# A change to a kernel

A Trainium2 kernel in raw Bass. Each change is traced through the code before it is run; then its result is given, and at the end why.

## The inputs

The reference program's inputs, by name, type and shape:

~~~text
x: float32 [4096, 512]
adj: float32 [4096, 4096]
L0_gnn_rel_pair_index: int32 [10000, 2]
L0_gnn_Wq: float32 [512, 512]
L0_gnn_bq: float32 [512]
L0_gnn_Wk: float32 [512, 512]
L0_gnn_bk: float32 [512]
L1_gnn_W: float32 [8, 512, 64]
L1_gnn_a1: float32 [8, 64]
L1_gnn_a2: float32 [8, 64]
L1_gnn_W1: float32 [256, 512]
L1_gnn_b1: float32 [256]
L1_gnn_W2: float32 [128, 256]
L1_gnn_b2: float32 [128]
L1_gnn_W3: float32 [256, 128]
L1_gnn_b3: float32 [256]
L1_gnn_W4: float32 [512, 256]
L1_gnn_b4: float32 [512]
~~~

## The kernel

This version passes the check below. Parts that the changes do not touch are left out, as marked.

~~~python
import concourse.bass as bass
from concourse import mybir
from contextlib import ExitStack
P = 128
N, F, H, DH = 4096, 512, 8, 64
NT, KF = N // P, F // P
RP, RC = 125, 80
RT = -(-RP * RC // P)
LIST = (RT + 1) * P
SEC, SECS = 512, N // 512
DS, NS = 256, N // 256
GT = 4
# ... lines 13 to 19 stand in the diff
CR = 16
DIAG, EPS = 1e-7, 1e-5
SHIFT = 34.0
BIG = 1.0e30
OFF = 16384.0
M1, M2, M3 = 256, 128, 256
f32, f16, i32, u8 = mybir.dt.float32, mybir.dt.float16, mybir.dt.int32, mybir.dt.uint8
ALU = mybir.AluOpType
ACT = mybir.ActivationFunctionType
AX = mybir.AxisListType.X
class Chain:
    def __init__(self, eng, sem, base=0):
        self.eng, self.sem, self.base, self.n = eng, sem, base, 0
    def then(self, ins):
        self.n += 1
        ins.then_inc(self.sem, 1)
        self.eng.wait_ge(self.sem, self.base + self.n)
def tiles_of(ap):
    return ap.rearrange("(t p) f -> p t f", p=P)
def stage(nc, ctx, of):
    sems = []
    def give_back():
        nc.clear_and_free_semaphores(sems)
        nc.all_engine_barrier()
    ctx.callback(give_back)
    def sb(name, shape, dt=f32):
        return ctx.enter_context(nc.sbuf_tensor(f"{of}_{name}", shape, dt))
    def ps(name, shape):
        return ctx.enter_context(nc.psum_tensor(f"{of}_{name}", shape, f32))
    def sem(name):
        sems.append(nc.alloc_semaphore(f"{of}_{name}"))
        return sems[-1]
    return sb, ps, sem
class Kept:
    pass
def make_kept(nc, ctx):
    k = Kept()
    def sb(name, shape, dt=f32):
        return ctx.enter_context(nc.sbuf_tensor(name, shape, dt))
# ... lines 59 to 61 left out
    k.before = sb("before", [P, P])
    k.ones = sb("ones", [P, P])
    k.w = sb("w", [P, KF, F])
    k.wa = sb("wa", [P, KF, 2 * H])
    k.scale = sb("scale", [P, 2])
    k.deg = sb("deg", [P, NT])
    k.nlist = sb("nlist", [P, 1], i32)
# ... lines 69 to 74 stand in the diff
    k.rel_d = dram("rel_d", [N, F])
    k.stats_d = dram("stats_d", [N, SR])
    k.coef_d = dram("coef_d", [N, CR])
    k.list_d = dram("list_d", [LIST, 1])
    k.tot_d = dram("tot_d", [1, P])
    k.x1_d = dram("x1_d", [N, F])
    k.trow_d = dram("trow_d", [H, N])
    k.empty_d = dram("empty_d", [N, 1])
    k.bcol_d = dram("bcol_d", [1, F])
    return k
def split_features(nc, k, ins, xs):
    with ExitStack() as ctx:
        sb, ps, sem = stage(nc, ctx, "split")
# ... lines 88 to 99 left out
        block = ctx.enter_context(nc.Block())
        @block.sync
        def _(sp):
            sp.dma_start(k.w[:, :, :], ins["W"].rearrange("(t p) f -> p t f", p=P)).then_inc(w_in, 16)
            sp.dma_start(a_row[:, 0, :], ins["a1"].broadcast_to([P, F])).then_inc(w_in, 16)
            sp.dma_start(a_row[:, 1, :], ins["a2"].broadcast_to([P, F])).then_inc(w_in, 16)
            for i in range(PIECES):
                sp.dma_start(x_sb[:, CH * i:CH * (i + 1), :],
                             tiles_of(ins["x"])[:, CH * i:CH * (i + 1), :]).then_inc(x_in[i], 16)
            sp.dma_start(k.ident[:, :], ins["ident"]).then_inc(const_in, 16)
            sp.dma_start(k.before[:, :], ins["before"]).then_inc(const_in, 16)
            sp.wait_ge(const_in, 32)
        @block.vector
        def _(dve):
# ... lines 114 to 130 left out
            nc.vector.tensor_reduce(own_max[:, :], part_max[:, :], AX, ALU.max).then_inc(own_ready, 1)
# ... lines 132 to 137 left out
            nc.vector.tensor_scalar(k.scale[:, 1:2].bitcast(i32), exponent[:, :],
                                    float(-(14 << 23)), None, ALU.add).then_inc(scale_ready, 1)
# ... lines 140 to 148 left out
        def _(gp):
            gp.wait_ge(own_ready, 1)
            nc.gpsimd.partition_all_reduce(all_max[:, :], own_max[:, :], P,
                                           bass.bass_isa.ReduceOp.max).then_inc(max_ready, 1)
        @block.scalar
        def _(act):
            act.wait_ge(scale_ready, 1)
            for i in range(PIECES):
                nc.scalar.activation(xs[:, CH * i:CH * (i + 1), 0:F], x_sb[:, CH * i:CH * (i + 1), :], ACT.Copy,
                                     scale=k.scale[:, 0:1]).then_inc(high_ready, 1)
def neighbour_sums(nc, k, ins, xs, key_row):
    with ExitStack() as ctx:
        sb, ps, sem = stage(nc, ctx, "sums")
        R = 4
# ... lines 163 to 168 left out
        blank = sb("blank", [P, LIST // P])
# ... lines 170 to 190 left out
        pool_step, gate, dve_step, keys_ready, sp_gate = sem("pool_step"), sem("gate"), sem("dve_step"), sem("keys_ready"), sem("sp_gate")
        flag_ld, tot_st, tot_ld, list_st, row_ld = (sem("flag_ld"), sem("tot_st"), sem("tot_ld"),
                                                    sem("list_st"), sem("row_ld"))
        block = ctx.enter_context(nc.Block())
        adj_t = tiles_of(ins["adj_t"])
        @block.sync
        def _(sp):
            sp.dma_start(pairs[:, :, :], ins["pairs"].rearrange("(p c) two -> p c two", p=RP)).then_inc(pairs_ld, 16)
            sp.sem_inc(agg_st, 16)
            def load(s, c):
                sp.wait_ge(cast_done, s * PIECES + c + 1)
                sp.sem_inc(sp_gate, 1)
                sp.dma_start(adj_in[:, c % R, :, :],
                             adj_t[:, CH * c:CH * (c + 1), bass.ds(s * SEC, SEC)]).then_inc(adj_ld[c % R], 16)
            def store_sums(s):
                sp.wait_ge(agg_ready, s + 2)
                sp.sem_inc(sp_gate, 1)
                sp.dma_start(tiles_of(k.agg_d)[:, bass.ds(s * 4, 4), :], agg[:, :, :]).then_inc(agg_st, 16)
# ... lines 209 to 216 left out
            sp.dma_start(k.list_d.rearrange("(p c) o -> p (c o)", p=P), blank[:, :]).then_inc(fills, 16)
# ... lines 218 to 227 left out
            sp.wait_ge(agg_st, 16 * (SECS + 1))
        @block.scalar
        def _(act):
            act.sem_inc(cast_done, R)
            with act.Fori(0, SECS) as s:
                for c in range(PIECES):
                    act.wait_ge(adj_ld[c % R], 16 * (2 * s + c // R + 1))
                    act.wait_ge(sums_done, s * PIECES + c + 1)
                    act.wait_ge(marked, s * PIECES + c + 1)
                    nc.scalar.activation(adj16[:, c % R, :, :], adj_in[:, c % R, :, :],
                                         ACT.Copy).then_inc(cast_done, 1)
# ... lines 239 to 285 left out
        def _(gp):
# ... lines 287 to 320 left out
            half = P // 2
# ... lines 322 to 373 left out
    got.earlier, got.count, got.index_f = sb("earlier", [P, P]), sb("count", [P, 1]), sb("index_f", [P, 1])
    return got
def relation_scores(nc, k, ins, key_row, att_all, weight_all):
    with ExitStack() as ctx:
        sb, ps, sem = stage(nc, ctx, "score")
# ... lines 379 to 407 left out
        dve_step, gate, blanks = sem("dve_step"), sem("gate"), sem("blanks")
        LINKS = 24
        block = ctx.enter_context(nc.Block())
        @block.sync
        def _(sp):
            sp.dma_start(wq[:, :, :], tiles_of(ins["wq_t"])).then_inc(w_ld, 16)
            sp.dma_start(wk[:, :, :], tiles_of(ins["wk_t"])).then_inc(w_ld, 16)
            sp.dma_start(bqk[:, 0, :], ins["bq"]).then_inc(w_ld, 16)
            sp.dma_start(bqk[:, 1, :], ins["bk"]).then_inc(w_ld, 16)
            sp.wait_ge(w_ld, 64)
            n = sp.value_load(k.nlist[0:1, 0:1], min_val=0, max_val=RP * RC)
            def tile(t):
                sp.wait_ge(tile_done, t + 1)
                sp.sem_inc(gate, 1)
                sp.dma_start(key_col[:, :], k.list_d[bass.ds(t * P, P), :]).then_inc(key_ld, 16)
            listed_tiles(sp, n, tile)
# ... lines 424 to 505 left out
        def _(act):
            act.wait_ge(blanks, 1)
            n = act.value_load(k.nlist[0:1, 0:1], min_val=0, max_val=RP * RC)
            def tile(t):
                act.wait_ge(turned, t + 1)
                nc.scalar.copy(xt_sub[:, :], ps_xs[:, :]).then_inc(turned_sb, 1)
                nc.scalar.copy(xt_obj[:, :], ps_xo[:, :]).then_inc(turned_sb, 1)
                act.wait_ge(qk_ready, t + 1)
                nc.scalar.copy(q_sb[:, :], ps_q[:, :]).then_inc(q_copied, 1)
                act.wait_ge(drop_ready, t + 1)
                nc.scalar.activation(ex[:, :, :], drop[:, :, :], ACT.Exp).then_inc(ex_ready, 1)
            listed_tiles(act, n, tile)
        @block.gpsimd
        def _(gp):
            gp.sem_inc(tile_done, 1)
            n = gp.value_load(k.nlist[0:1, 0:1], min_val=0, max_val=RP * RC)
            def tile(t):
# ... lines 523 to 531 left out
                gp.indirect_dma_start(k.stats_d, bass.IndirectOffsetOnAxis(ap=first_i[:, 0:1], axis=0), new[:, :],
                                      None, bounds_check=N - 1, oob_is_err=False).then_inc(new_st, 16)
# ... lines 534 to 536 left out
def node_coefficients(nc, k, ins, c_all, cx_all):
    with ExitStack() as ctx:
        sb, ps, sem = stage(nc, ctx, "coef")
# ... lines 540 to 545 left out
        rows = sb("rows", [P, NT, CR])
        diag_bias = sb("diag_bias", [P, 1])
        empty = sb("empty", [P, NT])
        st_ld, loop_ld, rows_st = sem("st_ld"), sem("loop_ld"), sem("rows_st")
        dve_step, ex_ready, bias_ready, rows_ready = sem("dve_step"), sem("ex_ready"), sem("bias_ready"), sem("rows_ready")
        block = ctx.enter_context(nc.Block())
        @block.sync
        def _(sp):
            sp.dma_start(stats[:, :, :], tiles_of(k.stats_d)).then_inc(st_ld, 16)
            sp.dma_start(loop[:, :], ins["adj_diag"]).then_inc(loop_ld, 16)
            sp.wait_ge(rows_ready, 1)
            sp.dma_start(tiles_of(k.coef_d), rows[:, :, :]).then_inc(rows_st, 16)
            sp.dma_start(k.empty_d.rearrange("(t p) o -> p (t o)", p=P), empty[:, :],
                         allow_slow_non_contiguous=True).then_inc(rows_st, 16)
            sp.wait_ge(rows_st, 32)
        @block.scalar
        def _(act):
            act.wait_ge(st_ld, 16)
            act.wait_ge(bias_ready, 1)
            nc.scalar.activation(ex0[:, :, :], stats[:, :, 0:H], ACT.Exp, scale=-1.0)
            nc.scalar.activation(exd[:, :, :], stats[:, :, 0:H], ACT.Exp, scale=-1.0,
                                 bias=diag_bias[:, 0:1]).then_inc(ex_ready, 1)
        @block.vector
        def _(dve):
# ... lines 570 to 583 left out
            nc.vector.tensor_copy(rows[:, :, 0:H], stats[:, :, 0:H]).then_inc(rows_ready, 1)
# ... lines 585 to 591 left out
def relation_values(nc, k, ins, att_all, weight_all):
    with ExitStack() as ctx:
        sb, ps, sem = stage(nc, ctx, "value")
# ... lines 595 to 601 left out
        rise, weight = sb("rise", [P, H]), sb("weight", [P, 1])
# ... lines 603 to 609 left out
        dve_step, gate = sem("dve_step"), sem("gate")
        LINKS = 16
        block = ctx.enter_context(nc.Block())
        @block.sync
        def _(sp):
            n = sp.value_load(k.nlist[0:1, 0:1], min_val=0, max_val=RP * RC)
            def tile(t):
                sp.wait_ge(tile_done, t + 1)
                sp.sem_inc(gate, 1)
                sp.dma_start(key_col[:, :], k.list_d[bass.ds(t * P, P), :]).then_inc(key_ld, 16)
            listed_tiles(sp, n, tile)
# ... lines 621 to 649 left out
        def _(pe):
            n = pe.value_load(k.nlist[0:1, 0:1], min_val=0, max_val=RP * RC)
            def tile(t):
                pe.wait_ge(diag_ready, t + 1)
                nc.tensor.matmul(ps_seg[:, 0:P], k.ones[:, :], diag[:, :], start=True,
                                 stop=True).then_inc(seg_ready, 1)
                pe.wait_ge(value_ready, t + 1)
                nc.tensor.matmul(ps_val[:, :], same[:, :], value[:, :], start=True,
                                 stop=True).then_inc(val_summed, 1)
            listed_tiles(pe, n, tile)
        @block.scalar
        def _(act):
            n = act.value_load(k.nlist[0:1, 0:1], min_val=0, max_val=RP * RC)
            def tile(t):
                act.wait_ge(drop_ready, t + 1)
                nc.scalar.activation(ex[:, :, :], drop[:, :, :], ACT.Exp).then_inc(ex_ready, 1)
            listed_tiles(act, n, tile)
        @block.gpsimd
        def _(gp):
            gp.sem_inc(tile_done, 1)
            n = gp.value_load(k.nlist[0:1, 0:1], min_val=0, max_val=RP * RC)
            def tile(t):
                gp.wait_ge(diag_ready, t + 1)
                gp.sem_inc(gate, 1)
                for rows, table, index in ((coef, k.coef_d, got.sub_i), (x_obj, ins["x"], got.obj_i),
                                           (rel_old, k.rel_d, got.sub_i)):
                    gp.indirect_dma_start(rows[:, :], None, table, bass.IndirectOffsetOnAxis(ap=index[:, 0:1], axis=0),
                                          bounds_check=N - 1, oob_is_err=False).then_inc(gath_ld, 16)
                gp.wait_ge(new_ready, t + 1)
                gp.sem_inc(gate, 1)
                gp.indirect_dma_start(k.rel_d, bass.IndirectOffsetOnAxis(ap=first_i[:, 0:1], axis=0), rel_new[:, :],
                                      None, bounds_check=N - 1, oob_is_err=False).then_inc(new_st, 16)
# ... lines 682 to 684 left out
def source_index(nc, k, ins, ls):
    with ExitStack() as ctx:
        sb, ps, sem = stage(nc, ctx, "index")
        upto = sb("upto", [P, P], f16)
        cum = sb("cum", [NT, NS, P])
        cnt, cnt16 = sb("cnt", [NT, NS]), sb("cnt16", [NT, NS], f16)
        excl = sb("excl", [NT, NS])
        one16 = sb("one16", [NT, P], f16)
# ... lines 693 to 698 stand in the diff
        ps_cum, ps_cnt = ps("ps_cum", [P, NS * P]), ps("ps_cnt", [P, 2, F])
        up_ready, cum_ps, cnt_ready, cnt_ps, sum_ready, diff_ps = (
            sem("up_ready"), sem("cum_ps"), sem("cnt_ready"), sem("cnt_ps"), sem("sum_ready"), sem("diff_ps"))
        iotas, dve_step, const_ld = sem("iotas"), sem("dve_step"), sem("const_ld")
        block = ctx.enter_context(nc.Block())
        @block.gpsimd
        def _(gp):
            nc.gpsimd.iota(slot_i[:, :], [[P, NT]], base=0, channel_multiplier=1)
            nc.gpsimd.iota(row_i[:, :], [[1, N]], base=0, channel_multiplier=0)
            nc.gpsimd.iota(sec_i[:, :], [[1, NS]], base=0, channel_multiplier=0).then_inc(iotas, 1)
        @block.sync
        def _(sp):
            sp.dma_start(ls.differ[:, :], ins["differ"]).then_inc(const_ld, 16)
            sp.dma_start(ls.tile_step[:, :], ins["tile_step"]).then_inc(const_ld, 16)
# ... lines 713 to 718 stand in the diff
                                        start=True, stop=True)
            last.then_inc(cum_ps, 1)
            pe.wait_ge(cnt_ready, 1)
# ... lines 722 to 728 left out
                                        start=True, stop=True)
            last.then_inc(diff_ps, 1)
        @block.vector
# ... lines 732 to 737 stand in the diff
            dve.wait_ge(iotas, 1)
            nc.vector.tensor_copy(ls.slot[:, :], slot_i[:, :])
            nc.vector.tensor_copy(ls.slot_row[:, :], row_i[:, :])
            nc.vector.tensor_copy(ls.sec_no[:, :], sec_i[:, :])
            dve.wait_ge(cum_ps, 1)
# ... lines 743 to 748 stand in the diff
            nc.vector.tensor_tensor(cum[:, :, :], sums, excl[:, :].unsqueeze(2).broadcast_to([NT, NS, P]),
                                    ALU.add).then_inc(sum_ready, 1)
            step.then(nc.vector.tensor_scalar(groups_i[:, :], ps_cnt[:, 1, 0:NS], float(GT * P - 1), None, ALU.add))
            step.then(nc.vector.tensor_single_scalar(groups_i[:, :], groups_i[:, :], (GT * P).bit_length() - 1,
                                                     ALU.arith_shift_right))
            step.then(nc.vector.tensor_scalar(groups_f[:, :], groups_i[:, :], float(MG), None, ALU.max))
# ... lines 755 to 771 left out
def section_groups(eng, k, s, group):
    both = eng.value_load(k.groups[0:1, bass.ds(s, 1)], min_val=MG, max_val=(NS - 1) * NT // GT * PACK + NT // GT)
    n = eng.snap(both % PACK, min_val=MG, max_val=NT // GT)
    first = eng.snap(both // PACK, min_val=0, max_val=(NS - 1) * NT // GT)
    for q in range(MG):
        group(q, first + q)
    with eng.If(n > MG):
        with eng.Fori(MG, NT // GT) as q:
            with eng.If(n > q):
                group(q, first + q)
def source_lists(nc, k, ls):
    with ExitStack() as ctx:
        sb, ps, sem = stage(nc, ctx, "list")
# ... lines 785 to 789 left out
        ones_ready, dve_step, gate = sem("ones_ready"), sem("dve_step"), sem("gate")
        found_kept = sem("found_kept")
        block = ctx.enter_context(nc.Block())
        @block.sync
        def _(sp):
            sp.wait_ge(k.rows_st, 16 * PIECES)
        @block.scalar
        def _(act):
            with act.Fori(0, NS) as s:
                def begin(q, g):
                    for b in range(GT):
                        act.wait_ge(chosen, GT * g + b + 1)
                        act.sem_inc(gate, 1)
                        nc.scalar.activation(begun[0:NT, b, :], ls.slot_row[:, bass.ds(q * GT * P + b * P, P)],
                                             ACT.Sign, bias=ls.lead[:, bass.ds(s, 1)]).then_inc(begun_ready, 1)
                section_groups(act, k, s, begin)
        @block.tensor
        def _(pe):
            pe.sem_inc(chosen, GT)
            pe.wait_ge(ones_ready, 1)
            with pe.Fori(0, NS) as s:
                def choose(q, g):
                    for b in range(GT):
                        pe.wait_ge(begun_ready, GT * g + b + 1)
                        pe.wait_ge(counted, GT * g + b + 1)
                        pe.sem_inc(gate, 1)
# ... lines 816 to 820 left out
        def _(dve):
            nc.vector.memset(begun[NT:TR, :, :], 1.0).then_inc(ones_ready, 1)
            dve.sem_inc(counted, GT)
            dve.sem_inc(found_kept, 1)
            with dve.Fori(0, NS) as s:
                def count(q, g):
                    dve.wait_ge(found_kept, g + 1)
                    for b in range(GT):
                        m = q * GT + b
                        dve.wait_ge(chosen, GT * g + b + 1 + GT)
# ... lines 831 to 834 left out
                    dve.wait_ge(dve_step, GT * (g + 1))
# ... lines 836 to 838 left out
def list_rows(nc, k, ls):
    with ExitStack() as ctx:
        sb, ps, sem = stage(nc, ctx, "rows")
        dve_step = sem("dve_step")
        block = ctx.enter_context(nc.Block())
        @block.vector
        def _(dve):
            step = Chain(dve, dve_step)
            step.then(nc.vector.tensor_tensor(ls.node[:, :, :], ls.node[:, :, :], ls.tile_node[:, :, :], ALU.add))
            nc.vector.tensor_copy(k.index[:, :, :, 0], ls.node[:, :, :])
            step.then(nc.vector.scalar_tensor_tensor(ls.node[:, :, :], ls.node[:, :, :], float(NS),
                                                     ls.sec_no[:, :].unsqueeze(2).broadcast_to([P, NS, NT]),
                                                     ALU.mult, ALU.add))
            nc.vector.tensor_scalar(k.index[:, :, :, 1], ls.node[:, :, :], float(N * NS - 1), None, ALU.min)
# ... lines 853 to 866 left out
def project_nodes(nc, k, ins, c_all, cx_all, row_all, sd_all, s_row, x_sum):
    with ExitStack() as ctx:
        sb, ps, sem = stage(nc, ctx, "node")
# ... lines 870 to 883 left out
        turned, turned_sb, projected, copied = sem("turned"), sem("turned_sb"), sem("projected"), sem("copied")
        dve_step, gate, pool_step = sem("dve_step"), sem("gate"), sem("pool_step")
        moments_ready, rstd_ready = sem("moments_ready"), sem("rstd_ready")
        LINKS = 3
        block = ctx.enter_context(nc.Block())
        @block.sync
        def _(sp):
            sp.sem_inc(x1_st[0], 16)
            sp.sem_inc(x1_st[1], 16)
            def load(t, b):
                sp.wait_ge(parts_used, t + 1)
                sp.sem_inc(gate, 1)
                for i, table in enumerate((k.agg_d, ins["x"], k.rel_d)):
                    sp.dma_start(parts[:, b, i, :], table[bass.ds(t * P, P), :]).then_inc(part_ld[b], 16)
            def store(t, b):
                sp.wait_ge(x1_ready, t + 1)
                sp.sem_inc(gate, 1)
                sp.dma_start(k.x1_d[bass.ds(t * P, P), :], x1[:, b, :]).then_inc(x1_st[b], 16)
# ... lines 902 to 912 left out
        def _(dve):
            dve.sem_inc(parts_used, 2)
            with dve.Fori(0, NT // 2) as pair:
                for b in range(2):
                    t = 2 * pair + b
                    step = Chain(dve, dve_step, t * LINKS)
                    dve.wait_ge(part_ld[b], 48 * (pair + 1))
# ... lines 920 to 929 left out
                    dve.wait_ge(x1_st[b], 16 * (pair + 1))
# ... lines 931 to 936 left out
        def _(gp):
            gp.sem_inc(x1_summed, 2)
            nc.gpsimd.memset(minus_half[:, :], -0.5)
            nc.gpsimd.memset(x_sum[:, :], 0.0).then_inc(pool_step, 1)
            gp.wait_ge(pool_step, 1)
            with gp.Fori(0, NT // 2) as pair:
                for b in range(2):
                    t = 2 * pair + b
                    gp.wait_ge(moments_ready, t + 1)
                    gp.sem_inc(gate, 1)
                    nc.gpsimd.tensor_scalar(rstd[:, b:b + 1], moments[:, b, 1:2], EPS, None,
                                            ALU.add).then_inc(pool_step, 1)
                    gp.wait_ge(pool_step, t + 2)
# ... lines 950 to 955 left out
        def _(pe):
# ... lines 957 to 963 left out
            def project(t, b):
                pe.wait_ge(turned_sb, t + 1)
                pe.wait_ge(copied, t + 1)
# ... lines 967 to 974 left out
            with pe.Fori(0, NT // 2 - 1) as pair:
                turn(2 * pair + 1, 1)
                project(2 * pair, 0)
                turn(2 * pair + 2, 0)
                project(2 * pair + 1, 1)
# ... lines 980 to 983 left out
        def _(act):
            act.sem_inc(copied, 2)
            def keep_turned(t, b):
                act.wait_ge(turned, t + 3)
# ... lines 988 to 994 stand in the diff
            keep_turned(0, 0)
            with act.Fori(0, NT // 2 - 1) as pair:
                keep_turned(2 * pair + 1, 1)
                keep_projected(2 * pair, 0)
                keep_turned(2 * pair + 2, 0)
                keep_projected(2 * pair + 1, 1)
# ... lines 1001 to 1003 left out
def attention_factors(nc, k, row_all, sd_all, s_row, x_sum, wh_sum):
    with ExitStack() as ctx:
        sb, ps, sem = stage(nc, ctx, "fact")
        d_own, d_max, d_col = sb("d_own", [P, H]), sb("d_max", [P, H]), sb("d_col", [H, 1])
        d_off = sb("d_off", [P, NT, H])
# ... lines 1009 to 1022 left out
        block = ctx.enter_context(nc.Block())
        @block.vector
        def _(dve):
# ... lines 1026 to 1028 left out
            nc.vector.tensor_reduce(d_own[:, :], sd_all[:, :, H:2 * H].rearrange("p t h -> p h t"), AX,
# ... lines 1030 to 1033 left out
            nc.vector.tensor_tensor(d_off[:, :, :], sd_all[:, :, H:2 * H],
                                    d_max[:, :].unsqueeze(1).broadcast_to([P, NT, H]),
                                    ALU.subtract).then_inc(off_ready, 1)
            dve.wait_ge(col_ready, 1)
            step.then(nc.vector.tensor_copy(d_col[:, :], ps_small[0:H, 0:1]))
            nc.vector.tensor_scalar(t_row[:, :], s_row[:, :], d_col[:, 0:1], 0.0, ALU.add,
                                    ALU.max).then_inc(z_ready, 1)
# ... lines 1041 to 1049 stand in the diff
                    v_fac[:, t:t + CH, :].unsqueeze(3).broadcast_to([P, CH, H, DH]), ALU.mult).then_inc(rows_ready, 1)
        @block.sync
        def _(sp):
            sp.wait_ge(shift_ready, 1)
            sp.dma_start(k.row_d[N:N + 1, :], no_row[:, :]).then_inc(no_row_st, 16)
            for t in range(0, NT, CH):
                sp.wait_ge(rows_ready, t // CH + 1)
                sp.dma_start(k.row_d[P * t:P * (t + CH), :].rearrange("(t p) f -> p t f", p=P),
                             row_all[:, t:t + CH, :]).then_inc(k.rows_st, 16)
            sp.wait_ge(no_row_st, 16)
        @block.gpsimd
        def _(gp):
            gp.wait_ge(own_ready, 1)
            nc.gpsimd.partition_all_reduce(d_max[:, :], d_own[:, :], P,
                                           bass.bass_isa.ReduceOp.max).then_inc(max_ready, 1)
        @block.tensor
        def _(pe):
            for f in range(KF):
                last = nc.tensor.matmul(ps_x[:, f:f + 1], x_sum[:, P * f:P * (f + 1)], k.ones[:, 0:1], start=True,
# ... lines 1069 to 1076 left out
            nc.tensor.matmul(ps_small[0:H, 0:1], d_max[0:1, :], k.ones[0:1, 0:1], start=True,
                             stop=True).then_inc(col_ready, 1)
        @block.scalar
        def _(act):
            act.wait_ge(shift_ready, 1)
# ... lines 1082 to 1088 stand in the diff
                                 bias=shift[0:H, 0:1]).then_inc(t_ready, 1)
            act.wait_ge(t_ready, 1)
            act.dma_start(k.trow_d, t_row[:, :]).then_inc(t_st, 16)
            act.wait_ge(t_st, 16)
def attend(nc, k, adj_rows, wh_sum, num_all, den_all):
    with ExitStack() as ctx:
        sb, ps, sem = stage(nc, ctx, "att")
        HALF = GT // 2
        index = sb("index", [P, 2, HALF, 2], i32)
# ... lines 1098 to 1146 stand in the diff
                            k.index[:, bass.ds(s, 1), bass.ds(q * GT + b, HALF), :]
                            .rearrange("p o t c -> p (o t) c")).then_inc(pool_step, 1)
                        gp.wait_ge(pool_step, 2 * g + half + 1)
                        gp.sem_inc(gate, 1)
                        for i in range(HALF):
                            gp.indirect_dma_start(edges[:, b + i, :], None, adj_rows,
# ... lines 1153 to 1194 stand in the diff
                                             start=first, stop=False)
                        for h in range(H):
                            at = 32 * (h % 4)
                            v = (DH + 1) * h + DH
                            last = nc.tensor.matmul(ps_den[h // 4][at:at + 32, 0:DS],
                                                    rows[:, b, v:v + 1].broadcast_to([P, 32]), weights[:, b, h, :],
# ... lines 1201 to 1227 stand in the diff
        den = sb("den", [P, 2, SEC])
        pick = sb("pick", [P, 4 * DH])
        low = sb("low", [P, 4, SEC])
        hid1, hid2, hid3 = sb("hid1", [P, 2, SEC]), sb("hid2", [P, SEC]), sb("hid3", [P, 2, SEC])
# ... lines 1232 to 1238 left out
        ps_spread = [ps(f"ps_spread{p}", [P, SEC]) for p in range(2)]
        ps_hid1 = [ps(f"ps_hid1{b}", [P, SEC]) for b in range(2)]
# ... lines 1241 to 1247 left out
        dve_step, pool_step, gate = sem("dve_step"), sem("pool_step"), sem("gate")
        moments_ready, rstd_ready, rstd_step = sem("moments_ready"), sem("rstd_ready"), sem("rstd_step")
        PARAMS = 9
        block = ctx.enter_context(nc.Block())
# ... lines 1252 to 1254 left out
        def _(sp):
            for dst, name in ((pick, "pick"), (b1, "b1"), (b2, "b2"), (b3, "b3"), (w3, "w3_t")):
                sp.dma_start(dst[:, :], ins[name]).then_inc(par_ld, 16)
            for dst, name in ((w1, "w1_t"), (w2, "w2_t"), (w4, "w4_t")):
                sp.dma_start(dst[:, :, :], tiles_of(ins[name])).then_inc(par_ld, 16)
            sp.dma_start(b4[:, :], ins["b4"].broadcast_to([P, F])).then_inc(par_ld, 16)
            with sp.Fori(0, SECS) as c:
                sp.wait_ge(y_part, 2 * c + 2)
                sp.sem_inc(gate, 1)
                sp.dma_start(base[:, :, :], tiles_of(k.x1_d)[:, bass.ds(4 * c, 4), :]).then_inc(x1_ld, 16)
        @block.vector
        def _(dve):
            dve.sem_inc(y_part, 2)
            def invert_sums(c):
                dve.wait_ge(den_spread, 2 * c + 2)
                nc.vector.reciprocal(den[:, :, :], den_all[:, :, cols(c)]).then_inc(den_ready, 1)
            def divide(c, half):
                dve.wait_ge(den_spread, 2 * c + half + 3)
                for p in range(2):
                    part = num_all[:, 2 * half + p, cols(c)]
                    last = nc.vector.tensor_tensor(part, part, ps_spread[p][:, :], ALU.mult)
                last.then_inc(ratio_ready, 1)
            def add_residual(c, half):
# ... lines 1278 to 1280 left out
                dve.wait_ge(y_mlp, 2 * c + half + 1)
# ... lines 1282 to 1285 left out
            def normalise(c):
# ... lines 1287 to 1291 left out
                dve.sem_inc(gate, 1)
# ... lines 1293 to 1330 left out
        def _(pe):
            pe.wait_ge(par_ld, 16 * PARAMS)
            pe.sem_inc(den_spread, 2)
            def spread_sums(c, half):
                pe.wait_ge(den_ready, c + 1)
                pe.wait_ge(ratio_ready, 2 * c + half + 1)
# ... lines 1337 to 1360 left out
            def output(c, half):
                pe.wait_ge(hid_ready, 3 * c + 3)
                pe.wait_ge(y_part, 2 * c + half + 2)
# ... lines 1364 to 1394 left out
        def _(act):
            act.wait_ge(par_ld, 16 * PARAMS)
            def elu(c):
# ... lines 1398 to 1400 left out
                part = num_all[:, :, cols(c)]
                nc.scalar.activation(low[:, :, :], part, ACT.Relu, scale=-1.0).then_inc(low_ready, 1)
                act.wait_ge(low_ready, c + 1)
                nc.scalar.activation(low[:, :, :], low[:, :, :], ACT.Exp, scale=-1.0)
                nc.scalar.activation(part, part, ACT.Relu).then_inc(exp_ready, 1)
            def hidden(c):
                act.wait_ge(mlp_ready, 3 * c + 1)
                nc.scalar.activation(hid1[:, 0, :], ps_hid1[0][:, :], ACT.Relu, bias=b1[:, 0:1])
                nc.scalar.activation(hid1[:, 1, :], ps_hid1[1][:, :], ACT.Relu, bias=b1[:, 1:2]).then_inc(hid_ready, 1)
                act.wait_ge(mlp_ready, 3 * c + 2)
                nc.scalar.activation(hid2[:, :], ps_hid23[0][:, :], ACT.Relu, bias=b2[:, 0:1]).then_inc(hid_ready, 1)
# ... lines 1412 to 1415 left out
                nc.scalar.activation(hid3[:, 1, :], ps_hid23[1][:, :], ACT.Relu, bias=b3[:, 1:2]).then_inc(hid_ready, 1)
# ... lines 1417 to 1424 left out
        def _(gp):
# ... lines 1426 to 1429 left out
            def finish_elu(c):
                gp.wait_ge(exp_ready, c + 1)
                gp.sem_inc(gate, 1)
                part = num_all[:, :, cols(c)]
                nc.gpsimd.tensor_scalar(low[:, :, :], low[:, :, :], -1.0, None, ALU.add).then_inc(pool_step, 1)
                gp.wait_ge(pool_step, c + 1)
                nc.gpsimd.tensor_tensor(part, part, low[:, :, :], ALU.add).then_inc(enc_ready, 1)
# ... lines 1437 to 1440 left out
            def end(c):
                gp.wait_ge(moments_ready, c + 1)
                gp.sem_inc(gate, 1)
# ... lines 1444 to 1447 left out
                gp.sem_inc(gate, 1)
                gp.dma_start(tiles_of(out)[:, bass.ds(4 * c, 4), :], y[:, :, :]).then_inc(out_st, 16)
# ... lines 1450 to 1460 left out
def build(nc, ins, out):
    with ExitStack() as ctx:
# ... lines 1463 to 1465 left out
        with nc.sbuf_tensor("key_row", [P, LIST], f32) as key_row:
            with nc.sbuf_tensor("xs", [P, NT, 2 * F], f16) as xs:
                split_features(nc, k, ins, xs)
                neighbour_sums(nc, k, ins, xs, key_row)
            with (nc.sbuf_tensor("att_all", [P, RT * H], f32) as att_all,
                  nc.sbuf_tensor("weight_all", [P, RT], f32) as weight_all):
# ... lines 1472 to 1474 left out
        wh_sum = ctx.enter_context(nc.sbuf_tensor("wh_sum", [1, F], f32))
        with nc.sbuf_tensor("row_all", [P, NT, ROW], f32) as row_all:
            with (nc.sbuf_tensor("sd_all", [P, NT, 2 * H], f32) as sd_all,
                  nc.sbuf_tensor("s_row", [H, N], f32) as s_row,
                  nc.sbuf_tensor("x_sum", [P, F], f32) as x_sum):
                project_nodes(nc, k, ins, c_all, cx_all, row_all, sd_all, s_row, x_sum)
                attention_factors(nc, k, row_all, sd_all, s_row, x_sum, wh_sum)
            with ExitStack() as lists:
                def sb(name, shape, dt=f32):
                    return lists.enter_context(nc.sbuf_tensor(f"lists_{name}", shape, dt))
                ls = make_lists(sb)
                source_index(nc, k, ins, ls)
                source_lists(nc, k, ls)
                list_rows(nc, k, ls)
        num_all = ctx.enter_context(nc.sbuf_tensor("num_all", [P, 4, N], f32))
# ... lines 1490 to 1495 stand in the diff
    "adj_t": lambda np, a: a["adj"].T,
    "adj_diag": lambda np, a: np.diagonal(a["adj"]).reshape(NT, P).T,
    "pairs": lambda np, a: a["L0_gnn_rel_pair_index"],
    "W": lambda np, a: a["L1_gnn_W"].transpose(1, 0, 2).reshape(F, H * DH),
# ... lines 1500 to 1536 left out
~~~

## The check

Each version is built for the chip and then run in the instruction-level simulator with its race detector on. The run must end, and the outputs must be finite and agree with the reference within bounds. A version can fail by a data race, a semaphore race, a deadlock, NaN or inf, wrong values, a read of memory that it has not written, or a refusal by the build. The simulator fills memory that was never written with NaN and refuses most reads of bytes that still belong to an earlier tile. The race detector takes semaphore waits and drains, with what follows from them, as order. Queue order serves between TensorE's matmuls and transposes, except in the row-tile case below; on another engine it does not order a compute instruction's write after an earlier compute instruction's read, whatever the distance. It also counts as data races, when nothing orders them, two engines on one PSUM bank and 32-partition quadrant, reads included; two matmuls from different row tiles of one tiling mode into one bank and quadrant; and two Pool instructions in which different Q7 cores both read or both write the same 16 partitions, the cores being counted from each operand's start partition. A wait on an engine's compute instruction covers its earlier compute instructions. Most reads of SBUF or PSUM bytes last written under another tensor's name are refused, padding included.

## Change 1, to the kernel above

~~~diff
--- before.py
+++ after.py
@@ -13,7 +13,8 @@
 TR = NT + 2
 PACK = 16
 MG = 3
-ROW = H * (DH + 1) + H
+GCOL = H * (DH + 1)
+ROW = GCOL + H + 1
 CH = 4
 PIECES = NT // CH
 SR = 32
@@ -69,6 +70,7 @@
     k.marks = sb("marks", [P, NS, NT], f16)
     k.groups = sb("groups", [P, NS], i32)
     k.index = sb("index", [P, NS, NT, 2], i32)
+    k.lonely = sb("lonely", [1, 1], i32)
     k.rows_st = ctx.enter_context(nc.semaphore("rows_st"))
     k.row_d = dram("row_d", [N + 1, ROW])
     k.agg_d = dram("agg_d", [N, F])
@@ -693,6 +695,8 @@
         slot_i, row_i, sec_i = sb("slot_i", [P, NT], i32), sb("row_i", [NT, N], i32), sb("sec_i", [P, NS], i32)
         total = sb("total", [P, NS])
         span = sb("span", [P, 2, NS])
+        alone, alone_sum = sb("alone", [P, NT]), sb("alone_sum", [P, 1])
+        ps_lone, alone_ready = ps("ps_lone", [P, F]), sem("alone_ready")
         rounded = sb("rounded", [TR, NS, P], f16)
         groups_i = sb("groups_i", [P, NS], i32)
         groups_f = sb("groups_f", [P, NS])
@@ -713,6 +717,8 @@
             sp.wait_ge(const_ld, 32)
         @block.tensor
         def _(pe):
+            pe.wait_ge(alone_ready, 1)
+            nc.tensor.matmul(ps_lone[0:1, 0:1], alone_sum[:, :], k.ones[:, 0:1], start=True, stop=True)
             pe.wait_ge(up_ready, 1)
             for s in range(NS):
                 last = nc.tensor.matmul(ps_cum[0:NT, P * s:P * (s + 1)], k.marks[:, s, :], upto[:, :],
@@ -732,6 +738,8 @@
         def _(dve):
             step = Chain(dve, dve_step)
             nc.vector.memset(one16[:, :], 1.0)
+            step.then(nc.vector.tensor_scalar(alone[:, :], k.deg[:, :], 0.0, None, ALU.is_equal))
+            nc.vector.tensor_reduce(alone_sum[:, :], alone[:, :], AX, ALU.add).then_inc(alone_ready, 1)
             nc.vector.memset(ls.node[:, :, :], float(P))
             nc.vector.memset(ls.tile_node[:, :, :], float(N - P))
             nc.vector.tensor_scalar(upto[:, :], k.before[:, :], -1.0, 1.0, ALU.mult, ALU.add).then_inc(up_ready, 1)
@@ -743,6 +751,7 @@
             sums = ps_cum[0:NT, :].rearrange("t (s p) -> t s p", p=P)
             nc.vector.tensor_copy(cnt16[:, :], sums[:, :, P - 1]).then_inc(cnt_ready, 1)
             step.then(nc.vector.tensor_copy(cnt[:, :], sums[:, :, P - 1]))
+            nc.vector.tensor_copy(k.lonely[:, :], ps_lone[0:1, 0:1])
             dve.wait_ge(cnt_ps, 1)
             step.then(nc.vector.tensor_tensor(excl[:, :], ps_cnt[0:NT, 0, 0:NS], cnt[:, :], ALU.subtract))
             nc.vector.tensor_scalar(ls.lead[:, :], excl[:, :], -1.0, 0.5, ALU.mult, ALU.add)
@@ -988,7 +997,7 @@
                 nc.scalar.copy(x1_t[:, b, :], ps_turn[b][:, :]).then_inc(turned_sb, 1)
             def keep_projected(t, b):
                 act.wait_ge(projected, t + 1)
-                nc.scalar.copy(row_all[:, bass.ds(t, 1), 0:H * (DH + 1)].rearrange("p o (h d) -> p (o h) d", d=DH + 1)[:, :, 0:DH],
+                nc.scalar.copy(row_all[:, bass.ds(t, 1), 0:GCOL].rearrange("p o (h d) -> p (o h) d", d=DH + 1)[:, :, 0:DH],
                                ps_wh[b][:, :].rearrange("p (h d) -> p h d", d=DH))
                 nc.scalar.copy(sd_all[:, bass.ds(t, 1), :].rearrange("p o h -> p (o h)"), ps_sd[b][:, 0:2 * H])
                 nc.scalar.copy(s_row[:, bass.ds(t * P, P)], ps_srow[b][0:H, 0:P]).then_inc(copied, 1)
@@ -1041,9 +1050,10 @@
             dve.wait_ge(sum_ready, 1)
             nc.vector.tensor_copy(wh_sum[:, :], ps_sum[0:1, :])
             dve.wait_ge(v_ready, 1)
-            v_rows = row_all[:, :, 0:H * (DH + 1)].rearrange("p t (h d) -> p t h d", d=DH + 1)
+            v_rows = row_all[:, :, 0:GCOL].rearrange("p t (h d) -> p t h d", d=DH + 1)
             nc.vector.tensor_copy(v_rows[:, :, :, DH], v_fac[:, :, :])
             dve.wait_ge(g_ready, 1)
+            nc.vector.tensor_scalar(row_all[:, :, ROW - 1], row_all[:, :, ROW - 2], -1.0, None, ALU.mult)
             for t in range(0, NT, CH):
                 nc.vector.tensor_tensor(
                     v_rows[:, t:t + CH, :, 0:DH], v_rows[:, t:t + CH, :, 0:DH],
@@ -1082,7 +1092,7 @@
             act.wait_ge(off_ready, 1)
             nc.scalar.activation(v_fac[:, :, :], d_off[:, :, :], ACT.Exp, scale=0.2,
                                  bias=shift[:, 0:1]).then_inc(v_ready, 1)
-            nc.scalar.activation(row_all[:, :, H * (DH + 1):ROW], d_off[:, :, :], ACT.Exp, scale=0.8,
+            nc.scalar.activation(row_all[:, :, GCOL:GCOL + H], d_off[:, :, :], ACT.Exp, scale=0.8,
                                  bias=shift[:, 0:1]).then_inc(g_ready, 1)
             act.wait_ge(z_ready, 1)
             nc.scalar.activation(t_row[:, :], t_row[:, :], ACT.Exp, scale=-0.8,
@@ -1098,49 +1108,52 @@
         rows = sb("rows", [P, GT, ROW])
         edges = sb("edges", [P, GT, DS])
         t_bc = sb("t_bc", [P, 2, H, DS])
-        empty = sb("empty", [1, DS])
-        n_row = sb("n_row", [1, 32])
+        higher = sb("higher", [P, GT, DS])
         weights = sb("weights", [P, GT, H, DS])
+        nothing = sb("nothing", [1, DS], f16)
         ps_num = [ps(f"ps_num{p}", [P, F]) for p in range(H // 2)]
         ps_den = [ps(f"ps_den{p}", [P, F]) for p in range(H // 4)]
         rows_ld = [sem(f"rows_ld{b}") for b in range(GT)]
         edges_ld = [sem(f"edges_ld{b}") for b in range(GT)]
-        made, used, summed, copied = sem("made"), sem("used"), sem("summed"), sem("copied")
-        t_ld, empty_ld, n_ready, pool_step, gate = (sem("t_ld"), sem("empty_ld"), sem("n_ready"), sem("pool_step"),
-                                                    sem("gate"))
+        made, multiplied, used, copied = sem("made"), sem("multiplied"), sem("used"), sem("copied")
+        t_ld, pool_step, blank, gate = sem("t_ld"), sem("pool_step"), sem("blank"), sem("gate")
+        risen, higher_ready = sem("risen"), sem("higher_ready")
         block = ctx.enter_context(nc.Block())
-        def sections(eng, section):
-            with eng.Fori(0, NS // 2) as pair:
-                with eng.Fori(0, 2) as odd:
-                    section(2 * pair + odd, odd)
         @block.sync
         def _(sp):
             def load_t(s, odd):
                 sp.dma_start(t_bc[:, odd, :, :], k.trow_d[:, bass.ds(s * DS, DS)].unsqueeze(0)
                              .broadcast_to([P, H, DS])).then_inc(t_ld, 16)
-            def load_empty(s):
-                sp.dma_start(empty[:, :], k.empty_d.rearrange("n o -> o n")[:, bass.ds(s * DS, DS)]).then_inc(empty_ld, 16)
             load_t(0, 0)
-            load_empty(0)
             sp.wait_ge(t_ld, 16)
             load_t(1, 1)
             with sp.Fori(0, NS // 2 - 1) as pair:
                 for odd in range(2):
                     s = 2 * pair + 2 + odd
-                    sp.wait_ge(summed, s - 1)
+                    sp.wait_ge(copied, s)
+                    sp.sem_inc(gate, 1)
                     sp.wait_ge(t_ld, 16 * s)
                     sp.sem_inc(gate, 1)
-                    load_empty(s - 1)
                     load_t(s, odd)
-            sp.wait_ge(summed, NS - 1)
-            load_empty(NS - 1)
         @block.gpsimd
         def _(gp):
-            def section(s, odd):
+            def multiply(g, b):
+                gp.wait_ge(higher_ready, GT * g + b + 1 + GT)
+                gp.wait_ge(used, GT * g + b + 1 + GT)
+                gp.sem_inc(gate, 1)
+                nc.gpsimd.tensor_tensor(weights[:, b, H - 1, :], higher[:, b, :], edges[:, b, :],
+                                        ALU.mult).then_inc(multiplied, 1)
+            gp.sem_inc(multiplied, GT)
+            nc.gpsimd.memset(nothing[:, :], 0.0)
+            nc.gpsimd.memset(higher[:, HALF:GT, :], 0.0)
+            nc.gpsimd.memset(edges[:, HALF:GT, :], 0.0).then_inc(blank, 1)
+            gp.wait_ge(blank, 1)
+            with gp.Fori(0, NS) as s:
                 def fetch(q, g):
                     for half in range(2):
                         b = HALF * half
                         gp.wait_ge(made, GT * g + b + HALF)
+                        gp.wait_ge(multiplied, GT * g + b + GT)
                         gp.sem_inc(gate, 1)
                         nc.gpsimd.tensor_copy(
                             index[:, half, :, :],
@@ -1153,42 +1166,82 @@
                                                   bass.IndirectOffsetOnAxis(ap=index[:, half, i, 1:2], axis=0),
                                                   bounds_check=N * NS - 1, oob_is_err=False).then_inc(edges_ld[b + i], 16)
                         for i in range(HALF):
-                            gp.wait_ge(used, GT * g + b + i + 1)
+                            gp.wait_ge(used, GT * g + b + i + 1 + GT)
                             gp.sem_inc(gate, 1)
                             gp.indirect_dma_start(rows[:, b + i, :], None, k.row_d,
                                                   bass.IndirectOffsetOnAxis(ap=index[:, half, i, 0:1], axis=0),
                                                   bounds_check=N, oob_is_err=False).then_inc(rows_ld[b + i], 16)
+                        for i in range(HALF):
+                            multiply(g - 1 + half, HALF * (1 - half) + i)
                 section_groups(gp, k, s, fetch)
-            sections(gp, section)
+            last = gp.value_load(k.groups[0:1, NS - 1:NS], min_val=MG, max_val=(NS - 1) * NT // GT * PACK + NT // GT)
+            end = gp.snap(last // PACK + last % PACK - 1, min_val=0, max_val=NS * NT // GT - 1)
+            for i in range(HALF):
+                multiply(end, HALF + i)
+        @block.scalar
+        def _(act):
+            act.sem_inc(copied, 1)
+            act.sem_inc(higher_ready, GT)
+            def copy_out(s, groups):
+                act.wait_ge(used, GT * groups + 2 * GT)
+                act.sem_inc(gate, 1)
+                for p in range(H // 2):
+                    nc.scalar.copy(num_all[:, p, bass.ds(s * DS, DS)], ps_num[p][:, 0:DS])
+                for p in range(H // 4):
+                    last = nc.scalar.copy(den_all[:, p, bass.ds(s * DS, DS)], ps_den[p][:, 0:DS])
+                last.then_inc(copied, 1)
+            def section(s, odd, copy_before):
+                act.wait_ge(t_ld, 16 * (s + 1))
+                def rise(q, g):
+                    for b in range(GT):
+                        act.wait_ge(edges_ld[b], 16 * (g + 1))
+                        act.wait_ge(rows_ld[b], 16 * (g + 1))
+                        act.wait_ge(multiplied, GT * g + b - 1 + GT)
+                        act.sem_inc(gate, 1)
+                        nc.scalar.activation(higher[:, b, :],
+                                             t_bc[:, bass.ds(odd, 1), H - 1, :].rearrange("p o i -> p (o i)"),
+                                             ACT.Relu, bias=rows[:, b, ROW - 1:ROW]).then_inc(risen, 1)
+                        act.wait_ge(risen, GT * g + b + 1)
+                        nc.scalar.activation(higher[:, b, :], higher[:, b, :], ACT.Identity,
+                                             bias=rows[:, b, ROW - 2:ROW - 1]).then_inc(higher_ready, 1)
+                        if copy_before and isinstance(q, int) and q == 0 and b == HALF - 1:
+                            copy_out(s - 1, g)
+                section_groups(act, k, s, rise)
+            section(0, 0, False)
+            with act.Fori(1, NS) as s:
+                section(s, act.snap(s % 2, min_val=0, max_val=1), True)
+            last = act.value_load(k.groups[0:1, NS - 1:NS], min_val=MG, max_val=(NS - 1) * NT // GT * PACK + NT // GT)
+            copy_out(NS - 1, act.snap(last // PACK + last % PACK, min_val=1, max_val=NS * NT // GT))
         @block.vector
         def _(dve):
-            nc.vector.memset(n_row[:, :], float(N)).then_inc(n_ready, 1)
             dve.sem_inc(made, GT)
-            def section(s, odd):
+            with dve.Fori(0, NS) as s:
+                odd = dve.snap(s % 2, min_val=0, max_val=1)
                 dve.wait_ge(t_ld, 16 * (s + 1))
                 def weigh(q, g):
                     for b in range(GT):
                         dve.wait_ge(edges_ld[b], 16 * (g + 1))
                         dve.wait_ge(rows_ld[b], 16 * (g + 1))
-                        dve.wait_ge(used, GT * g + b + 1)
-                        for h in range(H):
+                        dve.wait_ge(used, GT * g + b + 1 + GT)
+                        for h in range(H - 1):
                             last = nc.vector.scalar_tensor_tensor(
                                 weights[:, b, h, :], t_bc[:, bass.ds(odd, 1), h, :].rearrange("p o i -> p (o i)"),
-                                rows[:, b, ROW - H + h:ROW - H + h + 1], edges[:, b, :], ALU.max, ALU.mult)
+                                rows[:, b, GCOL + h:GCOL + h + 1], edges[:, b, :], ALU.max, ALU.mult)
                         last.then_inc(made, 1)
                 section_groups(dve, k, s, weigh)
-            sections(dve, section)
         @block.tensor
         def _(pe):
-            pe.sem_inc(used, GT)
-            pe.wait_ge(n_ready, 1)
-            def section(s, odd):
+            pe.sem_inc(used, 2 * GT)
+            pe.wait_ge(blank, 1)
+            with pe.Fori(0, NS) as s:
                 pe.wait_ge(copied, s + 1)
                 def add(q, g):
                     for b in range(GT):
                         first = isinstance(q, int) and q == 0 and b == 0
                         pe.wait_ge(made, GT * g + b + 1 + GT)
                         for h in range(H):
+                            if h == H - 1:
+                                pe.wait_ge(multiplied, GT * g + b + 1 + HALF + GT)
                             at = DH * (h % 2)
                             nc.tensor.matmul(ps_num[h // 2][at:at + DH, 0:DS],
                                              rows[:, b, (DH + 1) * h:(DH + 1) * h + DH], weights[:, b, h, :],
@@ -1201,27 +1254,59 @@
                                                     start=first, stop=False, tile_position=(0, at))
                         last.then_inc(used, 1)
                 section_groups(pe, k, s, add)
-                pe.wait_ge(empty_ld, 16 * (s + 1))
-                for h in range(H):
-                    at = DH * (h % 2)
-                    nc.tensor.matmul(ps_num[h // 2][at:at + DH, 0:DS], wh_sum[0:1, DH * h:DH * (h + 1)], empty[:, :],
-                                     start=False, stop=True)
-                for h in range(H):
-                    at = 32 * (h % 4)
-                    last = nc.tensor.matmul(ps_den[h // 4][at:at + 32, 0:DS], n_row[0:1, :], empty[:, :], start=False,
-                                            stop=True, tile_position=(0, at))
-                last.then_inc(summed, 1)
-            sections(pe, section)
-        @block.scalar
-        def _(act):
-            act.sem_inc(copied, 1)
-            with act.Fori(0, NS) as s:
-                act.wait_ge(summed, s + 1)
-                for p in range(H // 2):
-                    nc.scalar.copy(num_all[:, p, bass.ds(s * DS, DS)], ps_num[p][:, 0:DS])
-                for p in range(H // 4):
-                    last = nc.scalar.copy(den_all[:, p, bass.ds(s * DS, DS)], ps_den[p][:, 0:DS])
-                last.then_inc(copied, 1)
+                for sums in ps_num + ps_den:
+                    nc.tensor.matmul(sums[:, 0:DS], nothing[0:1, 0:P], nothing[0:1, :], start=False, stop=True)
+def lonely_nodes(nc, k, wh_sum, num_all, den_all):
+    with ExitStack() as ctx:
+        sb, ps, sem = stage(nc, ctx, "lone")
+        empty = sb("empty", [1, N])
+        flags = sb("flags", [1, SEC])
+        n_row = sb("n_row", [1, 32])
+        ps_num = [ps(f"ps_num{p}", [P, SEC]) for p in range(H // 2)]
+        ps_den = [ps(f"ps_den{p}", [P, SEC]) for p in range(H // 4)]
+        empty_ld, flags_ready, summed, added = sem("empty_ld"), sem("flags_ready"), sem("summed"), sem("added")
+        block = ctx.enter_context(nc.Block())
+        @block.sync
+        def _(sp):
+            lonely = sp.value_load(k.lonely[0:1, 0:1], min_val=0, max_val=N)
+            with sp.If(lonely > 0):
+                sp.dma_start(empty[:, :], k.empty_d.rearrange("n o -> o n")).then_inc(empty_ld, 16)
+                sp.wait_ge(empty_ld, 16)
+        @block.vector
+        def _(dve):
+            lonely = dve.value_load(k.lonely[0:1, 0:1], min_val=0, max_val=N)
+            with dve.If(lonely > 0):
+                dve.sem_inc(added, 1)
+                nc.vector.memset(n_row[:, :], float(N))
+                dve.wait_ge(empty_ld, 16)
+                with dve.Fori(0, SECS) as c:
+                    dve.wait_ge(summed, c + 1)
+                    nc.vector.tensor_copy(flags[:, :], empty[:, bass.ds(c * SEC, SEC)]).then_inc(flags_ready, 1)
+                    dve.wait_ge(summed, c + 2)
+                    for p in range(H // 2):
+                        part = num_all[:, p, bass.ds(c * SEC, SEC)]
+                        nc.vector.tensor_tensor(part, part, ps_num[p][:, :], ALU.add)
+                    for p in range(H // 4):
+                        part = den_all[:, p, bass.ds(c * SEC, SEC)]
+                        last = nc.vector.tensor_tensor(part, part, ps_den[p][:, :], ALU.add)
+                    last.then_inc(added, 1)
+        @block.tensor
+        def _(pe):
+            lonely = pe.value_load(k.lonely[0:1, 0:1], min_val=0, max_val=N)
+            with pe.If(lonely > 0):
+                pe.sem_inc(summed, 1)
+                with pe.Fori(0, SECS) as c:
+                    pe.wait_ge(flags_ready, c + 1)
+                    pe.wait_ge(added, c + 1)
+                    for h in range(H):
+                        at = DH * (h % 2)
+                        nc.tensor.matmul(ps_num[h // 2][at:at + DH, :], wh_sum[0:1, DH * h:DH * (h + 1)],
+                                         flags[:, :], start=True, stop=True)
+                    for h in range(H):
+                        at = 32 * (h % 4)
+                        last = nc.tensor.matmul(ps_den[h // 4][at:at + 32, :], n_row[0:1, :], flags[:, :],
+                                                start=True, stop=True, tile_position=(0, at))
+                    last.then_inc(summed, 1)
 def finish_nodes(nc, k, ins, num_all, den_all, out):
     with ExitStack() as ctx:
         sb, ps, sem = stage(nc, ctx, "fin")
@@ -1490,6 +1575,7 @@
         den_all = ctx.enter_context(nc.sbuf_tensor("den_all", [P, 2, N], f32))
         adj_rows = ins["adj_t"].rearrange("j (s i) -> (j s) i", i=DS)
         attend(nc, k, adj_rows, wh_sum, num_all, den_all)
+        lonely_nodes(nc, k, wh_sum, num_all, den_all)
         finish_nodes(nc, k, ins, num_all, den_all, out)
 _LAY = {
     "x": lambda np, a: a["x"],
~~~

### Trace

**Step 1, hunks in order.**
- Constants: `GCOL = 520`, `ROW` goes 528 → 529. It sizes `row_d`, `row_all`, `rows`.
- Kept: `k.lonely`, [1,1] i32.
- `source_index`: SBUF `alone`, `alone_sum`; PSUM `ps_lone`; semaphore `alone_ready`; one PE matmul; two DVE instructions; one DVE copy into `k.lonely`.
- `project_nodes`, `attention_factors`: slices renamed with `GCOL`; new column `ROW - 1` = minus column `ROW - 2`.
- `attend`: `empty`, `n_row`, `summed`, `empty_ld` are removed. `higher`, `nothing`, `multiplied`, `blank`, `risen`, `higher_ready` are added. Head 7's weight moves to ACT and Pool. ACT's copy out is now gated by `used`. PE ends each section with six zero matmuls.
- `lonely_nodes`: new stage, conditional on `k.lonely`.
- `build`: calls it.

**Step 2, `source_index`.** Is `alone_sum` complete when PE reads it? The `is_equal` goes through `step.then`, and the reduce increments `alone_ready`, which PE waits for. `ps_lone` is read by DVE after `dve.wait_ge(cum_ps, 1)`. That increment is on a later matmul, and a wait covers earlier ones. PSUM: `ps_cum` takes 4 banks, `ps_cnt` 2, `ps_lone` 1, so 7 of 8. The matmul has K=128, M=1, N=1 with fp32 on both sides, which is legal. DVE reaches `alone_ready` before any wait on PE, so no cycle forms.

**Step 3, row columns.** `GCOL:GCOL + H` is 520..527 and `ROW - 2` is 527, head 7's factor; `ROW - 1` is 528. The negation comes after `dve.wait_ge(g_ready, 1)`, and `rows_ready` is incremented by later DVE instructions, so the store covers it. The fill of `no_row` stands in left-out lines. Its store takes the whole row of width `ROW`.

**Step 4, the Pool pipeline.** Initial values: `made` 4, `multiplied` 4, `higher_ready` 4, `used` 8.
- g=0, half 0: `made >= 2` and `multiplied >= 4` pass. Slots 0 and 1 are gathered. `multiply(-1, 2)` waits `higher_ready >= 3` and `used >= 3`, both met. It reads `higher[2]`, `edges[2]`, set by the memsets and ordered by `blank`. `multiplied` becomes 5, then 6.
- half 1: `multiplied >= 6` passes; slots 2 and 3 are gathered; `multiply(0, 0)` waits `higher_ready >= 5` and `used >= 5`. It is the seventh.
- ACT for g=0, b=2 waits `multiplied >= 5`, so `multiply(-1, 2)` has finished with `higher[2]` before it is overwritten. b=3 waits 6. For g=1, b=0 it waits 7, which is `multiply(0, 0)`.
- PE for g=0, b=0, head 7 waits `multiplied >= 7`: the right one. For b=3 it waits 10, which is `multiply(0, 3)`.
- g=1, half 0: edges slot 0 waits `multiplied >= 8`, meaning `multiply(0, 1)` is done, and `made >= 6`, meaning slots 0 and 1 are weighed. Both readers of `edges` are covered.
- Rows for g=1, slot 0 wait `used >= 9`. PE's ninth follows `multiplied`, which follows ACT's `higher_ready`, so ACT's bias reads are covered too.
- Tail: `end` is the last group, and slots 2 and 3 are multiplied there.

**Step 5, does ACT's copy block the ring?** In section 1, group g, after b=1, ACT waits `used >= 4g + 8`. That needs `multiply(g-1, 3)`, which Pool issues in g's half 0 after gathers of slots 0 and 1. These wait for `used` up to 4g + 6, the previous group's slots 0 and 1, which need nothing from the new section. `higher_ready` for group g-1 was raised already. PE then waits `copied >= s + 1`: initial 1, and copy out of section 0 makes it 2 for s=1. No cycle is found.

**Step 6, `t_bc`.** SP waits `copied >= s` before loading section s. For s=2 that is 2, the copy of section 0. ACT's section 0 reads precede that copy, DVE's precede `used`. Both are covered.

**Step 7, what does the copy out wait for?** The old copy waited on `summed`, incremented by the last matmul of the section. Now:
`act.wait_ge(used, GT * groups + 2 * GT)`.
PE starts with `pe.sem_inc(used, 2 * GT)` = 8 and adds 1 per slot through `last.then_inc(used, 1)` inside `add`. With three groups in section 0, `used` reaches 8 + 12 = 20 at the last `add`. ACT in section 1 calls `copy_out(0, 3)`, which waits 4·3 + 8 = 20. So the threshold is met by the last accumulating matmul exactly.
After it, PE issues:
`for sums in ps_num + ps_den: nc.tensor.matmul(sums[:, 0:DS], nothing[0:1, 0:P], ..., start=False, stop=True)`.
These six matmuls write all four quadrants of all six banks and carry no increment.

**Step 8, does anything else order them before ACT?** PE's next act is `pe.wait_ge(copied, s + 1)`, which itself needs the ACT copy. ACT's waits before the copy are `t_ld`, `edges_ld`, `rows_ld`, `multiplied`, `risen` and `used`. Pool's `multiplied` rests on `used` up to values not beyond this one, and no later PE increment exists until `copied` is raised. A wait on `used` = 20 covers instructions before that matmul, not those behind it. So ACT's `nc.scalar.copy(num_all[:, p, ...], ps_num[p][:, 0:DS])` and PE's write to the same bank and quadrants have no order. The Trainium skill's PSUM page counts a TensorE write against a ScalarE read on one bank and quadrant as a collision, whatever the columns. That the added value is zero changes nothing, since it is still a write. The final `copy_out(NS - 1, ...)` has the same gap. At that last copy all groups' `used` plus 8 is again the threshold, with the six matmuls behind it.

**Step 9, the closing matmul itself.** f16 on both sides, K=1, M=128, N=256, start partition 0: legal. The bits are set over all quadrants by eight heads, so zeros are added. `nothing` is written before `blank`. The values stay right.

**Step 10, `lonely_nodes`.** `summed` starts at 1 and `added` at 1. c=0: DVE passes `summed >= 1`, copies flags, PE runs, `summed` becomes 2, DVE adds, `added` becomes 2, and PE passes c=1. `n_row` is memset before `flags_ready` on the same engine, so it is covered. `flags` for c=1 is rewritten after `summed >= 2`. Six banks. `empty` of 16 KiB stands beside 96 KiB of sums, after `attend`'s tensors are gone. No fault.

**Step 11, weighing.** Builder, space, pipeline and deadlock checks close. One gap stands: PE's six closing matmuls against ACT's copy out of the same six banks, unordered on every schedule and in all sixteen sections. The race detector is expected to report it at the first copy out. The forecast is a data race on PSUM.

Verdict before the run: it fails with a data race (chance of passing: 6 in 100).

### Result

The version failed with a data race.

~~~text
PsumBankConflict: PSUM bank conflict (core 0): Activation READ(att_ps_num0) and the earlier PE WRITE(att_ps_num0) both use PSUM bank 0, partitions 0-31, and nothing orders them: the earlier instruction is PE instruction #4317 and engine Activation is only synchronized with PE instructions through #4316.
Prior Instruction I-5139 :  PE Matmult out=[dt.float32@att_ps_num0_set:[[512, 128], [1, 256]]] in=[dt.float16@att_nothing_set:[[256, 1], [1, 256]], dt.float16@att_nothing_set:[[256, 1], [1, 128]]] start_tensor_calc=False stop_tensor_calc=True tile_size=(32, 128) tile_position=(0, 0) 
Current Instruction I-4197 : ACT TensorCopy out=[dt.float32@num_all_set:R[Activation_tmp_4204][[16384, 128], [1, 256]]] in=[dt.float32@att_ps_num0_set:[[512, 128], [1, 256]]] 
~~~

## Trying a fix

Steps 7 and 8 found this fault. PE instruction #4317 (I-5139) is the closing matmul from `att_nothing` into `att_ps_num0`; Activation's I-4197 is `copy_out`'s copy from that bank. Waiting on `used` covers PE only through #4316. All six closing writes need one completion signal.

~~~diff
--- before.py
+++ after.py
@@ -1118,5 +1118,5 @@
         made, multiplied, used, copied = sem("made"), sem("multiplied"), sem("used"), sem("copied")
         t_ld, pool_step, blank, gate = sem("t_ld"), sem("pool_step"), sem("blank"), sem("gate")
-        risen, higher_ready = sem("risen"), sem("higher_ready")
+        risen, higher_ready, closed = sem("risen"), sem("higher_ready"), sem("closed")
         block = ctx.enter_context(nc.Block())
         @block.sync
@@ -1185,4 +1185,5 @@
             def copy_out(s, groups):
                 act.wait_ge(used, GT * groups + 2 * GT)
+                act.wait_ge(closed, s + 1)
                 act.sem_inc(gate, 1)
                 for p in range(H // 2):
@@ -1256,5 +1257,6 @@
                 section_groups(pe, k, s, add)
                 for sums in ps_num + ps_den:
-                    nc.tensor.matmul(sums[:, 0:DS], nothing[0:1, 0:P], nothing[0:1, :], start=False, stop=True)
+                    last = nc.tensor.matmul(sums[:, 0:DS], nothing[0:1, 0:P], nothing[0:1, :], start=False, stop=True)
+                last.then_inc(closed, 1)
 def lonely_nodes(nc, k, wh_sum, num_all, den_all):
     with ExitStack() as ctx:
~~~

The sixth closing matmul of section `s` raises `closed` to `s + 1`, so every copy out, the final one included, follows all six writes. No cycle forms: the closing matmuls have no wait of their own, and PE waits for `copied` only behind them. The next increment follows that copy. One semaphore is added and no memory. The remaining risk is a fault in later sections or in `lonely_nodes`, which the first stop hid. Chance of passing: 86 in 100.

The patched version passed the check.

The run confirms that `closed` orders the copies out behind the closing matmuls, and it showed no further fault; the patched version was not run on a chip. The patch cures the fault and adds only the order that was missing. It gives up only the unsafe overlap of those matmuls with ACT's copy. The `used` wait that it keeps is now redundant, because `closed` follows the last `add`. The final `copy_out` is mended through the same function.

## Why change 1 failed

The check's rule decides the case: two engines on one PSUM bank and quadrant need an order, reads included, and a wait on an engine's compute instruction covers its earlier compute instructions, not later ones. Before the change, the section's last closing matmul raised `summed`, and ACT waited for it.

The PSUM page says the hardware neither arbitrates nor stalls: an overlap raises `PSUM_COLLISION` and colliding reads mostly return wrong data. The copied sums could be wrong on a chip where the two overlap (not run).

The trace in hindsight. The forecast was right. Steps 7 and 8 decided it and hold. Recounted: PE's `multiplied` waits 7 and 10, the rows wait 9, and the 96 KiB of sums all hold. Step 3 leaned on left-out lines for the fill of `no_row`. The patched version keeps the row columns, the Pool ring, the `t_bc` loads and `lonely_nodes`, and its pass settles those doubts for the check as far as its input reaches that code. The body of `lonely_nodes` runs only where `lonely > 0`, and the printed text does not show whether the check's input takes that branch. No second fault was named.

To carry over. When a reader's wait is moved from an end-of-section semaphore to a per-slot count, find which instruction meets the count. Then look for writes issued after it to the bytes, or to the PSUM bank and quadrant, that the reader takes and that nothing else orders, including ones that add only zero.
